# A change to a kernel

A Trainium2 kernel in raw Bass. Each change is traced through the code before it is run; then its result is given, and at the end why.

## The inputs

From the reference program:

~~~python
kernel_name = 'mk_sandwich_d1_jaxref_r8_b5ac5e'
~~~

The reference program's inputs, by name, type and shape:

~~~text
L0_attn_x: float32 [8, 256, 128]
L0_attn_Wq: float32 [128, 128]
L0_attn_bq: float32 [128]
L0_attn_Wk: float32 [128, 128]
L0_attn_bk: float32 [128]
L0_attn_Wv: float32 [128, 128]
L0_attn_bv: float32 [128]
L0_attn_q_conv: float32 [128, 4]
L0_attn_k_conv: float32 [128, 4]
L0_attn_v_conv: float32 [128, 4]
L0_attn_Wa: float32 [128, 16]
L0_attn_ba: float32 [16]
L0_attn_Wb: float32 [128, 16]
L0_attn_bb: float32 [16]
L0_attn_Wg: float32 [128, 128]
L0_attn_bg: float32 [128]
L0_attn_gn_scale: float32 [128]
L0_attn_gn_bias: float32 [128]
L0_attn_Wo: float32 [128, 128]
L0_attn_bo: float32 [128]
L0_ffn_norm_weight: float32 [128]
L0_ffn_router_weight: float32 [8, 128]
L0_ffn_gate_up_weight: float32 [8, 704, 128]
L0_ffn_down_weight: float32 [8, 128, 352]
L0_ffn_residual_alpha: float32 []
~~~

## The kernel

This version passes the check below. Parts that the changes do not touch are left out, as marked.

~~~python
import concourse.bass as bass
from concourse import mybir
from contextlib import ExitStack
F32 = mybir.dt.float32
I32 = mybir.dt.int32
ALU = mybir.AluOpType
ACT = mybir.ActivationFunctionType
AX = mybir.AxisListType
P = 128
B, S = 8, 256
H, D = 16, 8
NE, HID = 8, 352
C = 8
NH = 2
SH = S // NH
CH = SH // C
NC = S // C
T = B * S // P
G = 4
TG = T // G
N = TG * P
KW = 4
PAD = S + KW - 1
LN_EPS, GN_EPS, RMS_EPS, QK_EPS = 1e-5, 1e-5, 1e-6, 1e-6
HC = [(0, 128), (128, 128), (256, 96)]
NLOW = C * (C - 1) // 2
LOW = [sum(C - 1 - k for k in range(i)) for i in range(C)]
DB = 32
NB = S // DB
CB = DB // C
SLOTS = D + C
RING = 4
DL = D // 2
NT = (B * S * 2 + NE * (P - 1)) // P
ROW = P + 2
TPG = 4
XG = -(-NT // TPG)
SLOTS_DVE = [1, 3, 5, 7, 8, 9, 10, 11, 12]
class Steps:
    def __init__(self, eng, sem):
        self.eng, self.sem, self.n = eng, sem, 0
    def step(self, ins):
        ins.then_inc(self.sem, 1)
        self.n = self.n + 1
    def link(self, ins):
        self.step(ins)
        self.eng.wait_ge(self.sem, self.n)
    def wait(self):
        self.eng.wait_ge(self.sem, self.n)
def group(g):
    return g // 2, TG * (g % 2)
def out_product(eng, slots, s, n, qn, states, us, aq_low, aq_diag, signal):
    dst = slots[:, s].rearrange("p (c r) d -> p r c d", r=C)
    c0, c1 = n * CB, (n + 1) * CB
# ... lines 55 to 70 left out
def products(s):
    return 2 if D <= s < SLOTS - 1 else 1
def build(nc, x, Wq, bq, Wk, bk, Wv, bv, q_conv, k_conv, v_conv, Wa, ba, Wb, bb, Wg, bg,
          gn_scale, gn_bias, Wo, bo, norm_w, router_t, gu_t, down_t, res_alpha, conv_rows, head_mask, batch_mask, out):
    ctx = ExitStack()
    with ctx:
        def sb(name, shape):
            return ctx.enter_context(nc.sbuf_tensor(name, shape, F32))
        def sem(name):
            return ctx.enter_context(nc.semaphore(name))
        qkv_d = nc.dram_tensor("qkv_scratch", [NH, 3, B, P, SH], F32, kind="Internal").ap()
        ab_d = nc.dram_tensor("ab_scratch", [NH, 2, B, H, SH], F32, kind="Internal").ap()
        o_d = nc.dram_tensor("o_scratch", [NB, B, P, DB], F32, kind="Internal").ap()
        xs_d = nc.dram_tensor("routed_rows", [XG * TPG * P, ROW], F32, kind="Internal").ap()
        y_d = nc.dram_tensor("expert_rows", [2 * B * S + XG * TPG * P, P], F32, kind="Internal").ap()
# ... lines 86 to 99 left out
        ident = sb("ident", [P, P])
# ... lines 101 to 109 left out
        qs = sb("qs", [P, 2, 3, TG, P])
# ... lines 111 to 116 left out
        us = sb("us", [P, S, D])
        ring = sb("ring", [P, 2 * RING * C * D * (D + 1)])
        ws = ring[:, :].rearrange("p (c r d e) -> p c r d e", c=2 * RING, r=C, d=D)
        states = sb("states", [P, NC + 1, D * D])
        outer = sb("outer", [P, 2, D * D, C + 1])
        slots_buf = sb("slots_buf", [P, 8192])
# ... lines 123 to 136 left out
        rms = sb("rms", [P, T])
# ... lines 138 to 141 left out
        empty = sb("empty", [P, ROW])
        l_tri = sb("l_tri", [P, P])
        all_ones = sb("all_ones", [P, 2 * P])
        tile_no = sb("tile_no", [P, NT + 1])
        tile_e = sb("tile_e", [P, NT + 1])
        tile_cmp = sb("tile_cmp", [P, NT + 1, NE])
# ... lines 148 to 151 left out
        slot_f = sb("slot_f", [P, T, 2])
        slot_i = ctx.enter_context(nc.sbuf_tensor("slot_i", [P, T, 2], I32))
        tile_ei = ctx.enter_context(nc.sbuf_tensor("tile_ei", [P, NT + 1], I32))
        meta = sb("meta", [P, XG * TPG, 2])
        row_no = sb("row_no", [P, XG * TPG])
        past = sb("past", [P, XG * TPG])
        dest = ctx.enter_context(nc.sbuf_tensor("dest", [P, XG * TPG], I32))
# ... lines 159 to 162 left out
        r_s = sb("r_s", [P, 6, T])
# ... lines 164 to 166 left out
        TMP = (C - 1) * CH * D
# ... lines 168 to 176 left out
        h_all = kn[:, :, :].rearrange("p t d -> p (t d)").rearrange("p (i f) -> p i f", i=T)
        nm = [qs[:, :, :, :, :].rearrange("p a w j t -> p (a w j t)")[:, 0:T * ROW].rearrange("p (i f) -> p i f", i=T),
              states[:, :, :].rearrange("p c f -> p (c f)")[:, 0:T * ROW].rearrange("p (i f) -> p i f", i=T)]
        nm_all = us[:, :, :].rearrange("p t d -> p (t d)").rearrange("p (i f) -> p i f", i=T)
        xnT = qn[:, :, :].rearrange("p t d -> p (t d)")
        GU = 2 * HID
        o1, o2 = XG * TPG * P, XG * TPG * P + 2 * GU
        xgT = slots_buf[:, 0:o1]
        gu_cur = slots_buf[:, o1:o2].rearrange("p (k n) -> p k n", k=2)
        hidden = slots_buf[:, o2:o2 + 6 * P].rearrange("p (k n) -> p k n", k=2)
        down_cur = wx[:, :, :].rearrange("p t d -> p (t d)")[:, 0:6 * P].rearrange("p (k j n) -> p k j n", k=2, j=3)
        y_sb = wx[:, :, :].rearrange("p t d -> p (t d)")[:, 6 * P:8 * P].rearrange("p (k n) -> p k n", k=2)
        xg = us[:, :, :].rearrange("p t d -> p (t d)")[:, 0:2 * TPG * ROW].rearrange("p (k j f) -> p k j f", k=2, j=TPG)
# ... lines 190 to 192 left out
        banks = ctx.enter_context(nc.psum_tensor("banks", [P, 8, N], F32))
# ... lines 194 to 202 left out
        og_out = [sem(f"og_out{n}") for n in range(NB)]
# ... lines 204 to 208 left out
        xn_ready, xT_psum, xnT_ready = sem("xn_ready"), sem("xT_psum"), sem("xnT_ready")
# ... lines 210 to 225 left out
        empty_ready, rows_clear = sem("empty_ready"), sem("rows_clear")
        onehot_ready, rank_psum, slot_ready, id_ready = sem("onehot_ready"), sem("rank_psum"), sem("slot_ready"), sem("id_ready")
        nm_two_ready, weight_ready, sent = sem("nm_two_ready"), sem("weight_ready"), sem("rows_sent")
        xg_in = [sem(f"xg_in{k}") for k in range(2)]
        meta_ready, xgT_psum, xgT_ready = sem("meta_ready"), sem("xgT_psum"), sem("xgT_ready")
        gu_cur_ready, down_cur_ready = sem("gu_cur_ready"), sem("down_cur_ready")
        gu_psum, gate_done, hid_ready = sem("gu_psum"), sem("gate_done"), sem("hid_ready")
        down_psum, y_sb_ready = sem("down_psum"), sem("y_sb_ready")
        y_out = [sem(f"y_out{k}") for k in range(2)]
# ... lines 235 to 237 left out
        N_CONV, N_BIAS, N_EARLY, N_W = 4, 9, 3, 7
        x_v = x.rearrange("(b h p) f -> h p b f", h=NH, p=P)
        @block.sync
        def _(sp):
# ... lines 242 to 262 left out
            sp.wait_ge(empty_ready, 3)
            sp.dma_start(xs_d.rearrange("(j p) f -> p j f", p=P),
                         empty[:, :].unsqueeze(1).broadcast_to([P, XG * TPG, ROW])).then_inc(rows_clear, 16)
# ... lines 266 to 281 left out
            for n in range(NB):
                sp.wait_ge(og_sum, n + 1)
                sp.dma_start(o_d[n].rearrange("b (h d) t -> (b h) d t", h=H), og[:, n]).then_inc(og_out[n], 16)
                sp.wait_ge(og_out[n], 16)
                sp.dma_start(gT[:, n], o_d[n].rearrange("b p t -> p b t")).then_inc(gT_in, 16)
            for q, (h0, m) in enumerate(HC):
                sp.dma_start(down_w[0:m, :, q, :], down_t[:, h0:h0 + m, :].rearrange("e p n -> p e n")).then_inc(down_in, 16)
            sp.wait_ge(sent, 2 * T * 16)
            for k in range(XG):
                if k >= 2:
                    sp.wait_ge(xgT_psum, k - 1)
                    sp.wait_ge(meta_ready, k - 1)
                sp.dma_start(xg[:, k % 2], xs_d.rearrange("(j p) f -> p j f", p=P)[:, k * TPG:(k + 1) * TPG, :]
                             ).then_inc(xg_in[k % 2], 16)
            for k in range(2):
                sp.wait_ge(y_out[k], 16 * ((NT + 1 - k) // 2))
            for g in range(G):
                sp.dma_start(y_in[g], y_d[0:2 * B * S, :].rearrange("(i p k) f -> p i k f", p=P, k=2)[:, g * TG:(g + 1) * TG]
# ... lines 300 to 306 left out
        def _(act):
# ... lines 308 to 314 left out
            def squares(h):
                act.wait_ge(raw_in[h], 2 * 16)
                if h:
                    act.wait_ge(u_ready, h)
                nc.scalar.activation(square, raw[:, h, 0:2].rearrange("p w d t -> p (w d t)"),
                                     ACT.Square).then_inc(sq_ready, 1)
                act.wait_ge(ss_ready, h + 1)
                nc.scalar.activation(rn[:, :, :], ss[:, :, :], ACT.Sqrt).then_inc(root_ready, 1)
            def move_aq(h):
                act.wait_ge(qk_psum, h + 1)
                nc.scalar.copy(aq_low[:, :, h * CH:(h + 1) * CH],
                               banks[:, 6, 0:NLOW * CH].rearrange("p (m c) -> p m c", m=NLOW)).then_inc(aq_moved, 1)
                nc.scalar.copy(aq_diag[:, :, h * CH:(h + 1) * CH],
                               banks[:, 7, 0:C * CH].rearrange("p (m c) -> p m c", m=C)).then_inc(aq_moved, 1)
            def pad(g):
                h, b0 = group(g)
                act.wait_ge(xT_psum, g + 1)
                nc.scalar.copy(x_pad[:, b0:b0 + TG, KW - 1 + h * SH:KW - 1 + (h + 1) * SH],
                               banks[:, 0, :].rearrange("p (b t) -> p b t", b=TG)).then_inc(xnT_ready, 1)
# ... lines 334 to 395 left out
            for g in range(G):
# ... lines 397 to 399 left out
                for j in range(TG):
                    i = g * TG + j
                    nc.scalar.activation(xn[:, g % 2, j, :], banks[:, 4 + g, j * P:(j + 1) * P], ACT.Identity,
                                         scale=rstd[:, i:i + 1], bias=shift[:, i:i + 1]).then_inc(ln_ready, 1)
            act.wait_ge(w_in, N_W * 16)
            for g in range(G):
                tl = slice(g * TG, (g + 1) * TG)
                act.wait_ge(xn_ready, (G + g + 1) * TG)
                nc.scalar.copy(nm[1][:, tl, 0:P], nm[0][:, tl, 0:P]).then_inc(nm_two_ready, 1)
                act.wait_ge(xT_psum, G + g + 1)
                nc.scalar.activation(xnT[:, g * N:(g + 1) * N], banks[:, g, :], ACT.Copy,
                                     scale=normw_sb[:, 0:1]).then_inc(xnT_ready, 1)
            act.wait_ge(exp_in, 1)
            nc.scalar.activation(r_b[:, :, :], r_a[:, :, :], ACT.Exp).then_inc(exp_done, 1)
            for k in range(XG):
                act.wait_ge(xgT_psum, k + 1)
                nc.scalar.activation(xgT[:, k * N:(k + 1) * N], banks[:, 7 * (k % 2), :], ACT.Copy,
                                     scale=normw_sb[:, 0:1]).then_inc(xgT_ready, 1)
            def gate(j, k, first=False):
                act.wait_ge(gu_psum, j + 1)
                if not first:
                    act.wait_ge(down_psum, j - 1)
                nc.scalar.activation(hidden[:, k, :], banks[:, 1 + k, 0:3 * P], ACT.Silu).then_inc(gate_done, 1)
            def result(j, k, sent_rows=None):
                act.wait_ge(down_psum, j + 1)
                if sent_rows is not None:
                    act.wait_ge(y_out[k], sent_rows)
                nc.scalar.activation(y_sb[:, k, :], banks[:, 5 + k, 0:P], ACT.Copy,
                                     scale=meta[:, bass.ds(j, 1), 1]).then_inc(y_sb_ready, 1)
            act.wait_ge(meta_ready, XG)
            gate(0, 0, True)
            gate(1, 1, True)
            result(0, 0)
            gate(2, 0)
            result(1, 1)
            with act.Fori(0, (NT - 3) // 2) as it:
                gate(it * 2 + 3, 1)
                result(it * 2 + 2, 0, it * 16 + 16)
                gate(it * 2 + 4, 0)
                result(it * 2 + 3, 1, it * 16 + 16)
# ... lines 440 to 447 left out
        def _(pool):
# ... lines 449 to 452 left out
            gp.affine_select(out=ident[:, :], in_=ident[:, :], compare_op=ALU.not_equal, fill=1.0, base=0,
                             pattern=[[-1, P]], channel_multiplier=1).then_inc(const_ready, 1)
            gp.memset(x_pad[:, :, 0:KW - 1], 0.0).then_inc(const_ready, 1)
            gp.memset(empty[:, 0:P], 0.0).then_inc(empty_ready, 1)
            gp.memset(empty[:, P + 1:ROW], 0.0).then_inc(empty_ready, 1)
            gp.memset(empty[:, P:P + 1], float(2 * B * S)).then_inc(empty_ready, 1)
            def root(n):
                pool.wait_ge(var_ready, n + 1)
                k = (n % G) * TG
                gp.tensor_tensor(rstd[:, k:k + TG], mv[:, k:k + TG, 1], mhalf[:, :], ALU.pow).then_inc(rstd_ready, 1)
            root(0)
            root(1)
            gp.memset(states[:, 0, 0:D * DL], 0.0).then_inc(scan, 1)
            gp.memset(states[:, 0, D * DL:D * D], 0.0).then_inc(scan, 1)
            gp.iota(ranks[:, :], pattern=[[-1, NE]], base=NE, channel_multiplier=0,
                    allow_small_or_imprecise_dtypes=True).then_inc(const_ready, 1)
            gp.memset(all_ones[:, :], 1.0).then_inc(const_ready, 1)
            own.step(gp.memset(zeros[:, :], 0.0))
            own.step(gp.iota(row_no[:, :], pattern=[[P, XG * TPG]], base=0, channel_multiplier=1,
                             allow_small_or_imprecise_dtypes=True))
            own.step(gp.memset(l_tri[:, :], 1.0))
            gp.iota(tile_no[:, :], pattern=[[1, NT + 1]], base=0, channel_multiplier=0,
                    allow_small_or_imprecise_dtypes=True).then_inc(const_ready, 1)
            root(2)
            root(3)
            own.wait()
            gp.affine_select(out=l_tri[:, :], in_=l_tri[:, :], compare_op=ALU.is_gt, fill=0.0, base=0,
                             pattern=[[1, P]], channel_multiplier=-1).then_inc(const_ready, 1)
            k4 = kn[:, :, :].rearrange("p (c r) e -> p r c e", r=C)
            q4 = qn[:, :, :].rearrange("p (c r) e -> p r c e", r=C)
# ... lines 483 to 541 left out
            for g in range(G):
                pool.wait_ge(rms_in, g + 1)
                k = g * TG
                gp.tensor_tensor(rms[:, k:k + TG], rms[:, k:k + TG], mhalf[:, :], ALU.pow).then_inc(rms_ready, 1)
            for k in range(2):
                pool.wait_ge(og_out[NB - 1], 16)
                gp.iota(nm[k][:, :, P], pattern=[[2 * P, T]], base=k, channel_multiplier=2,
                        allow_small_or_imprecise_dtypes=True).then_inc(id_ready, 1)
            pool.wait_ge(rows_clear, 16)
            pool.wait_ge(xn_ready, 2 * G * TG)
            pool.wait_ge(nm_two_ready, G)
            pool.wait_ge(id_ready, 2)
            pool.wait_ge(weight_ready, 2)
            pool.wait_ge(slot_ready, 1)
            for i in range(T):
                for k in range(2):
                    gp.indirect_dma_start(
                        out=xs_d, out_offset=bass.IndirectOffsetOnAxis(ap=slot_i[:, i, k:k + 1], axis=0),
                        in_=nm[k][:, i, :], in_offset=None).then_inc(sent, 16)
            for k in range(XG):
                pool.wait_ge(xg_in[k % 2], 16 * (k // 2 + 1))
                gp.tensor_copy(meta[:, k * TPG:(k + 1) * TPG, :], xg[:, k % 2, :, P:ROW]).then_inc(meta_ready, 1)
            pool.wait_ge(meta_ready, XG)
            own.link(gp.tensor_scalar(past[:, :], meta[:, :, 0], float(2 * B * S), None, ALU.is_ge))
            own.link(gp.tensor_tensor(past[:, :], past[:, :], row_no[:, :], ALU.mult))
            own.link(gp.tensor_tensor(past[:, :], past[:, :], meta[:, :, 0], ALU.add))
            own.link(gp.tensor_copy(dest[:, :], past[:, :]))
            for j in range(NT):
                k = j % 2
                pool.wait_ge(y_sb_ready, j + 1)
                gp.indirect_dma_start(out=y_d, out_offset=bass.IndirectOffsetOnAxis(ap=dest[:, j:j + 1], axis=0),
                                      in_=y_sb[:, k, :], in_offset=None).then_inc(y_out[k], 16)
# ... lines 574 to 576 left out
        def _(dve):
# ... lines 578 to 580 left out
            def statistics(g, src):
                for j in range(TG):
                    own.step(v.bn_stats(stats[:, g * TG + j, :], src(j)))
                own.wait()
                for j in range(TG):
                    own.step(v.bn_aggr(mv[:, g * TG + j, :], stats[:, g * TG + j, :]))
                own.wait()
                k = slice(g * TG, (g + 1) * TG)
                v.tensor_scalar(mv[:, k, 1], mv[:, k, 1], LN_EPS, None, ALU.add).then_inc(var_ready, 1)
            def await_root():
                roots[0] += 1
                dve.wait_ge(rstd_ready, roots[0])
            def scale_shift(g):
                await_root()
                k = slice(g * TG, (g + 1) * TG)
                v.scalar_tensor_tensor(shift[:, k], mv[:, k, 0], -1.0, rstd[:, k], ALU.mult, ALU.mult).then_inc(shift_ready, 1)
# ... lines 597 to 612 left out
            def ln_in(g):
                h, b0 = group(g)
                k = g * TG
                dve.wait_ge(x_in[g], 16)
                statistics(g, lambda j: x_bh[:, b0 + j, h, :])
                await_root()
                if g >= 2:
                    dve.wait_ge(xT_psum, g - 1)
                for j in range(TG):
                    v.tensor_scalar(xn[:, g % 2, j, :], x_bh[:, b0 + j, h, :], mv[:, k + j, 0:1], rstd[:, k + j:k + j + 1],
                                    ALU.subtract, ALU.mult).then_inc(xn_ready, 1)
            def edges(g):
                for w in range(3):
                    dve.wait_ge(proj_psum, 5 * g + w + 1)
                    for t in range(KW - 1):
                        col = banks[:, 1 + w, :].rearrange("p (b t) -> p b t", b=TG)[:, :, t]
                        v.tensor_scalar(col, col, conv_b[:, w, KW - 2 - t:KW - 1 - t], None,
                                        ALU.subtract).then_inc(edge_ready, 1)
# ... lines 631 to 774 left out
            for g in range(G):
                dve.wait_ge(rms_ready, g + 1)
                for j in range(TG):
                    i = g * TG + j
                    v.tensor_scalar(nm[0][:, i, 0:P], h_all[:, i, :], rms[:, i:i + 1], None, ALU.mult).then_inc(xn_ready, 1)
# ... lines 780 to 805 left out
            for k in (2, 3):
                own.step(v.tensor_tensor(r_s[:, k, :], r_s[:, k, :], r_s[:, 4, :], ALU.mult))
            own.wait()
            for k in range(2):
                v.tensor_copy(nm[k][:, :, P + 1], r_s[:, 2 + k, :]).then_inc(weight_ready, 1)
            flat = lambda a: a[:, :, :, :].rearrange("p e i k -> p (e i k)")
            dve.wait_ge(rank_psum, 1)
            prefix, total = banks[:, 5, 0:2 * P], banks[:, 6, 0:2 * P]
            own.link(v.tensor_tensor_scan(flat(incl), all_ones[:, :], total, 0.0, ALU.mult, ALU.add))
# ... lines 815 to 821 left out
            own.link(v.tensor_scalar(tiles, tiles, 8388608.0, None, ALU.add))
            own.link(v.tensor_scalar(tiles, tiles, 8388608.0, None, ALU.subtract))
# ... lines 824 to 831 left out
            v.tensor_copy(slot_i[:, :, :], slot_f[:, :, :]).then_inc(slot_ready, 1)
# ... lines 833 to 837 left out
            def expert(j):
                return dve.value_load(tile_ei[0:1, bass.ds(j, 1)], min_val=0, max_val=NE - 1)
            def copy_gu(j, k, e):
                v.tensor_scalar(gu_cur[:, k, :], gu_w[:, bass.ds(e, 1), :].rearrange("p a n -> p (a n)"), 1.0, None,
                                ALU.mult).then_inc(gu_cur_ready, 1)
            def copy_down(j, k, e):
                v.tensor_scalar(down_cur[:, k].rearrange("p j n -> p (j n)"),
                                down_w[:, bass.ds(e, 1)].rearrange("p a j n -> p (a j n)"), 1.0, None,
                                ALU.mult).then_inc(down_cur_ready, 1)
            def hide(j, k):
                dve.wait_ge(gate_done, j + 1)
                v.tensor_tensor(hidden[:, k, :], hidden[:, k, :], banks[:, 3 + k, 0:3 * P], ALU.mult).then_inc(hid_ready, 1)
# ... lines 850 to 887 left out
        def _(pe):
            mm = nc.tensor.matmul
            pe.wait_ge(const_ready, 2)
            def transpose(g):
                pe.wait_ge(xn_ready, (g + 1) * TG)
                if g:
                    pe.wait_ge(xnT_ready, g)
                for j in range(TG):
                    ins = nc.tensor.transpose(banks[:, 0, j * P:(j + 1) * P], xn[:, g % 2, j, :], ident[:, :])
                ins.then_inc(xT_psum, 1)
            def sum_qk(h):
                pe.wait_ge(qk_ready, C * (h + 1))
                if h:
                    pe.wait_ge(aq_moved, 2 * h)
                for m0, m1, bank in ((0, NLOW, 6), (NLOW, NLOW + C, 7)):
                    for e in range(D):
                        ins = mm(banks[:, bank, 0:(m1 - m0) * CH], ident[:, :], qk[:, m0:m1, :, e],
                                 start=(e == 0), stop=(e == D - 1))
                ins.then_inc(qk_psum, 1)
# ... lines 907 to 954 left out
            for g in range(G):
                for j in range(TG):
# ... lines 957 to 959 left out
                    ins = mm(dst, yT[:, i // NH, (i % NH) * P:(i % NH + 1) * P], w_o[:, :], start=True, stop=True)
                ins.then_inc(wo_psum, 1)
            for g in range(G):
                pe.wait_ge(xn_ready, (G + g + 1) * TG)
                for j in range(TG):
                    ins = nc.tensor.transpose(banks[:, g, j * P:(j + 1) * P], nm[0][:, g * TG + j, 0:P], ident[:, :])
                ins.then_inc(xT_psum, 1)
            pe.wait_ge(xnT_ready, 2 * G)
            for i in range(T):
                ins = mm(banks[:, 4, i * NE:(i + 1) * NE], xnT[:, i * P:(i + 1) * P], w_router[:, :], start=True, stop=True)
            ins.then_inc(logit_psum, 1)
            pe.wait_ge(onehot_ready, 2)
            pe.wait_ge(const_ready, 6)
            oh = onehot[:, :, :, :].rearrange("p e i k -> p (e i k)")
            mm(banks[:, 5, 0:2 * P], l_tri[:, :], oh, start=True, stop=True)
            mm(banks[:, 6, 0:2 * P], all_ones[:, 0:P], oh, start=True, stop=True).then_inc(rank_psum, 1)
            for k in range(2):
                for bank in (1 + k, 3 + k):
                    mm(banks[:, bank, 0:3 * P], zeros[:, :], oh[:, 0:1].broadcast_to([P, 3 * P]), start=True, stop=True)
            for k in range(XG):
                pe.wait_ge(xg_in[k % 2], 16 * (k // 2 + 1))
                if k >= 2:
                    pe.wait_ge(xgT_ready, k - 1)
                for j in range(TPG):
                    ins = nc.tensor.transpose(banks[:, 7 * (k % 2), j * P:(j + 1) * P], xg[:, k % 2, j, 0:P], ident[:, :])
                ins.then_inc(xgT_psum, 1)
            pe.wait_ge(xgT_ready, XG)
            def gate_up(j, k, first=False):
                pe.wait_ge(gu_cur_ready, j + 1)
                if not first:
                    pe.wait_ge(hid_ready, j - 1)
                rhs = xgT[:, bass.ds(j * P, P)]
                for bank, at in ((1 + k, 0), (3 + k, HID)):
                    for q, (h0, m) in enumerate(HC):
                        ins = mm(banks[0:m, bank, q * P:(q + 1) * P], gu_cur[:, k, at + h0:at + h0 + m], rhs,
                                 start=True, stop=True)
                ins.then_inc(gu_psum, 1)
            def down(j, k, first=False):
                pe.wait_ge(down_cur_ready, j + 1)
                pe.wait_ge(hid_ready, j + 1)
                if not first:
                    pe.wait_ge(y_sb_ready, j - 1)
                for q, (_, m) in enumerate(HC):
                    ins = mm(banks[:, 5 + k, 0:P], hidden[0:m, k, q * P:(q + 1) * P], down_cur[0:m, k, q, :],
                             start=(q == 0), stop=(q == 2))
                ins.then_inc(down_psum, 1)
            gate_up(0, 0, True)
            gate_up(1, 1, True)
            down(0, 0, True)
            gate_up(2, 0)
            down(1, 1, True)
            with pe.Fori(0, (NT - 3) // 2) as it:
                for k in (1, 0):
                    j = it * 2 + (3 if k else 4)
                    gate_up(j, k)
                    down(j - 1, 1 - k)
            down(NT - 1, 0)
_INS = ['L0_attn_x', 'L0_attn_Wq', 'L0_attn_bq', 'L0_attn_Wk', 'L0_attn_bk', 'L0_attn_Wv', 'L0_attn_bv',
# ... lines 1018 to 1021 left out
def kernel(**inputs):
# ... lines 1023 to 1034 left out
    for name in _INS:
        a = _np.ascontiguousarray(laid[name])
        arrays[f"in_{name}_dram"] = a
        args.append(nc.dram_tensor(f"in_{name}_dram", a.shape, _mybir.dt.from_np(a.dtype), kind="ExternalInput").ap())
# ... lines 1039 to 1043 left out
    for name, a in masks.items():
        arrays[f"in_{name}_dram"] = a
        args.append(nc.dram_tensor(f"in_{name}_dram", a.shape, _mybir.dt.from_np(a.dtype), kind="ExternalInput").ap())
    res = nc.dram_tensor("out_0_dram", (B * S, P), F32, kind="ExternalOutput").ap()
# ... lines 1048 to 1051 left out
~~~

## The check

Each version is built for the chip and then run in the instruction-level simulator with its race detector on. The run must end, and the outputs must be finite and agree with the reference within bounds. A version can fail by a data race, a semaphore race, a deadlock, NaN or inf, wrong values, a read of memory that it has not written, or a refusal by the build. The simulator fills memory that was never written with NaN and refuses most reads of bytes that still belong to an earlier tile.

## Change 1, to the kernel above

~~~diff
--- before.py
+++ after.py
@@ -32,9 +32,7 @@
 RING = 4
 DL = D // 2
 NT = (B * S * 2 + NE * (P - 1)) // P
-ROW = P + 2
-TPG = 4
-XG = -(-NT // TPG)
+RG = 4
 SLOTS_DVE = [1, 3, 5, 7, 8, 9, 10, 11, 12]
 class Steps:
     def __init__(self, eng, sem):
@@ -81,8 +79,8 @@
         qkv_d = nc.dram_tensor("qkv_scratch", [NH, 3, B, P, SH], F32, kind="Internal").ap()
         ab_d = nc.dram_tensor("ab_scratch", [NH, 2, B, H, SH], F32, kind="Internal").ap()
         o_d = nc.dram_tensor("o_scratch", [NB, B, P, DB], F32, kind="Internal").ap()
-        xs_d = nc.dram_tensor("routed_rows", [XG * TPG * P, ROW], F32, kind="Internal").ap()
-        y_d = nc.dram_tensor("expert_rows", [2 * B * S + XG * TPG * P, P], F32, kind="Internal").ap()
+        nm_d = nc.dram_tensor("expert_inputs", [B * S, P], F32, kind="Internal").ap()
+        y_d = nc.dram_tensor("expert_rows", [2 * B * S + NT * P, P], F32, kind="Internal").ap()
         w_proj = sb("w_proj", [P, 4, P])
         w_tap = sb("w_tap", [P, 3, KW, P])
         w_ab = sb("w_ab", [P, 2 * H])
@@ -139,23 +137,28 @@
         gn_s = sb("gn_s", [P, 8])
         gn_rhs = sb("gn_rhs", [P, 2, B])
         gn_ab = sb("gn_ab", [P, 2, B])
-        empty = sb("empty", [P, ROW])
         l_tri = sb("l_tri", [P, P])
         all_ones = sb("all_ones", [P, 2 * P])
-        tile_no = sb("tile_no", [P, NT + 1])
+        col_no = sb("col_no", [P, P])
+        token_no = sb("token_no", [P, T, 2])
+        past_no = sb("past_no", [P, NT])
         tile_e = sb("tile_e", [P, NT + 1])
+        tile_no = col_no[:, 0:NT + 1]
         tile_cmp = sb("tile_cmp", [P, NT + 1, NE])
         onehot = sb("onehot", [P, NE, T, 2])
         incl = sb("incl", [P, NE, T, 2])
         place = sb("place", [P, NE, T, 2])
         r_e = sb("r_e", [P, 6, NE])
+        weight = sb("weight", [P, T, 2])
         slot_f = sb("slot_f", [P, T, 2])
-        slot_i = ctx.enter_context(nc.sbuf_tensor("slot_i", [P, T, 2], I32))
         tile_ei = ctx.enter_context(nc.sbuf_tensor("tile_ei", [P, NT + 1], I32))
-        meta = sb("meta", [P, XG * TPG, 2])
-        row_no = sb("row_no", [P, XG * TPG])
-        past = sb("past", [P, XG * TPG])
-        dest = ctx.enter_context(nc.sbuf_tensor("dest", [P, XG * TPG], I32))
+        tile_of = sb("tile_of", [P, T, 2])
+        row_of = sb("row_of", [P, T, 2])
+        dest_f = sb("dest_f", [P, NT])
+        src_f = sb("src_f", [P, NT])
+        row_w = sb("row_w", [P, NT])
+        dest = ctx.enter_context(nc.sbuf_tensor("dest", [P, NT], I32))
+        src = ctx.enter_context(nc.sbuf_tensor("src", [P, NT], I32))
         r_a = sb("r_a", [P, T, NE])
         r_b = sb("r_b", [P, T, NE])
         r_one = sb("r_one", [P, T, NE])
@@ -175,18 +178,21 @@
         gT = slots_buf[:, SLOTS * DB * D:SLOTS * DB * D + B * S].rearrange("p (n b t) -> p n b t", n=NB, b=B)
         yT = wx[:, :, :].rearrange("p t d -> p (t d)").rearrange("p (b t) -> p b t", b=B)
         h_all = kn[:, :, :].rearrange("p t d -> p (t d)").rearrange("p (i f) -> p i f", i=T)
-        nm = [qs[:, :, :, :, :].rearrange("p a w j t -> p (a w j t)")[:, 0:T * ROW].rearrange("p (i f) -> p i f", i=T),
-              states[:, :, :].rearrange("p c f -> p (c f)")[:, 0:T * ROW].rearrange("p (i f) -> p i f", i=T)]
+        nm = qs[:, :, :, :, :].rearrange("p a w j t -> p (a w j t)")[:, 0:T * P].rearrange("p (i f) -> p i f", i=T)
         nm_all = us[:, :, :].rearrange("p t d -> p (t d)").rearrange("p (i f) -> p i f", i=T)
         xnT = qn[:, :, :].rearrange("p t d -> p (t d)")
         GU = 2 * HID
-        o1, o2 = XG * TPG * P, XG * TPG * P + 2 * GU
-        xgT = slots_buf[:, 0:o1]
-        gu_cur = slots_buf[:, o1:o2].rearrange("p (k n) -> p k n", k=2)
-        hidden = slots_buf[:, o2:o2 + 6 * P].rearrange("p (k n) -> p k n", k=2)
+        FT = 2 * T
+        row_hot = slots_buf[:, 0:FT * P].rearrange("p (c r) -> p c r", c=FT)
+        tile_hot = slots_buf[:, FT * P:FT * (P + 2 * NT)].rearrange("p (c w t) -> p c w t", c=FT, w=2)
+        o1 = FT * (P + 2 * NT)
+        hidden = slots_buf[:, o1:o1 + 6 * P].rearrange("p (k n) -> p k n", k=2)
+        states_flat = states[:, :, :].rearrange("p c f -> p (c f)")
+        xgT = states_flat[:, 0:2 * P].rearrange("p (k n) -> p k n", k=2)
+        gu_cur = states_flat[:, 2 * P:2 * P + 2 * GU].rearrange("p (k n) -> p k n", k=2)
         down_cur = wx[:, :, :].rearrange("p t d -> p (t d)")[:, 0:6 * P].rearrange("p (k j n) -> p k j n", k=2, j=3)
         y_sb = wx[:, :, :].rearrange("p t d -> p (t d)")[:, 6 * P:8 * P].rearrange("p (k n) -> p k n", k=2)
-        xg = us[:, :, :].rearrange("p t d -> p (t d)")[:, 0:2 * TPG * ROW].rearrange("p (k j f) -> p k j f", k=2, j=TPG)
+        xg = us[:, :, :].rearrange("p t d -> p (t d)")[:, 0:RG * P].rearrange("p (k f) -> p k f", k=RG)
         y_in = [m.rearrange("p (j k f) -> p j k f", j=TG, k=2) for m in (
             gateT[:, :, :].rearrange("p b t -> p (b t)")[:, 0:2 * N], gateT[:, :, :].rearrange("p b t -> p (b t)")[:, 2 * N:4 * N],
             xnT[:, 0:2 * N], xnT[:, 2 * N:4 * N])]
@@ -223,11 +229,13 @@
         shift_ready, ln_ready = sem("shift_ready"), sem("ln_ready")
         rms_in, rms_ready = sem("rms_in"), sem("rms_ready")
         logit_psum, exp_in, exp_done = sem("logit_psum"), sem("exp_in"), sem("exp_done")
-        empty_ready, rows_clear = sem("empty_ready"), sem("rows_clear")
-        onehot_ready, rank_psum, slot_ready, id_ready = sem("onehot_ready"), sem("rank_psum"), sem("slot_ready"), sem("id_ready")
-        nm_two_ready, weight_ready, sent = sem("nm_two_ready"), sem("weight_ready"), sem("rows_sent")
-        xg_in = [sem(f"xg_in{k}") for k in range(2)]
-        meta_ready, xgT_psum, xgT_ready = sem("meta_ready"), sem("xgT_psum"), sem("xgT_ready")
+        onehot_ready, rank_psum, tables_ready = sem("onehot_ready"), sem("rank_psum"), sem("tables_ready")
+        nm_out, at_ready, tile_hot_ready = sem("nm_out"), sem("at_ready"), sem("tile_hot_ready")
+        one_tile_ready, numbers_ready = sem("one_tile_ready"), sem("numbers_ready")
+        row_hot_ready, rows_psum = sem("row_hot_ready"), sem("rows_psum")
+        src_ready, dest_ready, row_w_ready = sem("src_ready"), sem("dest_ready"), sem("row_w_ready")
+        xg_in = [sem(f"xg_in{k}") for k in range(RG)]
+        xgT_psum, xgT_ready = sem("xgT_psum"), sem("xgT_ready")
         gu_cur_ready, down_cur_ready = sem("gu_cur_ready"), sem("down_cur_ready")
         gu_psum, gate_done, hid_ready = sem("gu_psum"), sem("gate_done"), sem("hid_ready")
         down_psum, y_sb_ready = sem("down_psum"), sem("y_sb_ready")
@@ -260,9 +268,6 @@
             sp.dma_start(alpha_sb[:, :], res_alpha.partition_broadcast(P)).then_inc(w_in, 16)
             sp.dma_start(h_mask[:, :], head_mask).then_inc(row_in, 16)
             sp.dma_start(b_mask[:, :], batch_mask).then_inc(row_in, 16)
-            sp.wait_ge(empty_ready, 3)
-            sp.dma_start(xs_d.rearrange("(j p) f -> p j f", p=P),
-                         empty[:, :].unsqueeze(1).broadcast_to([P, XG * TPG, ROW])).then_inc(rows_clear, 16)
             for g in range(G):
                 h, b0 = group(g)
                 for w in range(3):
@@ -286,13 +291,10 @@
                 sp.dma_start(gT[:, n], o_d[n].rearrange("b p t -> p b t")).then_inc(gT_in, 16)
             for q, (h0, m) in enumerate(HC):
                 sp.dma_start(down_w[0:m, :, q, :], down_t[:, h0:h0 + m, :].rearrange("e p n -> p e n")).then_inc(down_in, 16)
-            sp.wait_ge(sent, 2 * T * 16)
-            for k in range(XG):
-                if k >= 2:
-                    sp.wait_ge(xgT_psum, k - 1)
-                    sp.wait_ge(meta_ready, k - 1)
-                sp.dma_start(xg[:, k % 2], xs_d.rearrange("(j p) f -> p j f", p=P)[:, k * TPG:(k + 1) * TPG, :]
-                             ).then_inc(xg_in[k % 2], 16)
+            for g in range(G):
+                sp.wait_ge(xn_ready, (G + g + 1) * TG)
+                sp.dma_start(nm_d.rearrange("(i p) f -> p i f", p=P)[:, g * TG:(g + 1) * TG],
+                             nm[:, g * TG:(g + 1) * TG, :]).then_inc(nm_out, 16)
             for k in range(2):
                 sp.wait_ge(y_out[k], 16 * ((NT + 1 - k) // 2))
             for g in range(G):
@@ -403,17 +405,16 @@
                                          scale=rstd[:, i:i + 1], bias=shift[:, i:i + 1]).then_inc(ln_ready, 1)
             act.wait_ge(w_in, N_W * 16)
             for g in range(G):
-                tl = slice(g * TG, (g + 1) * TG)
-                act.wait_ge(xn_ready, (G + g + 1) * TG)
-                nc.scalar.copy(nm[1][:, tl, 0:P], nm[0][:, tl, 0:P]).then_inc(nm_two_ready, 1)
                 act.wait_ge(xT_psum, G + g + 1)
                 nc.scalar.activation(xnT[:, g * N:(g + 1) * N], banks[:, g, :], ACT.Copy,
                                      scale=normw_sb[:, 0:1]).then_inc(xnT_ready, 1)
             act.wait_ge(exp_in, 1)
             nc.scalar.activation(r_b[:, :, :], r_a[:, :, :], ACT.Exp).then_inc(exp_done, 1)
-            for k in range(XG):
-                act.wait_ge(xgT_psum, k + 1)
-                nc.scalar.activation(xgT[:, k * N:(k + 1) * N], banks[:, 7 * (k % 2), :], ACT.Copy,
+            def rows(j, k, first=False):
+                act.wait_ge(xgT_psum, j + 1)
+                if not first:
+                    act.wait_ge(gu_psum, j - 1)
+                nc.scalar.activation(xgT[:, k, :], banks[:, 7 * k, 0:P], ACT.Copy,
                                      scale=normw_sb[:, 0:1]).then_inc(xgT_ready, 1)
             def gate(j, k, first=False):
                 act.wait_ge(gu_psum, j + 1)
@@ -425,18 +426,28 @@
                 if sent_rows is not None:
                     act.wait_ge(y_out[k], sent_rows)
                 nc.scalar.activation(y_sb[:, k, :], banks[:, 5 + k, 0:P], ACT.Copy,
-                                     scale=meta[:, bass.ds(j, 1), 1]).then_inc(y_sb_ready, 1)
-            act.wait_ge(meta_ready, XG)
+                                     scale=row_w[:, bass.ds(j, 1)]).then_inc(y_sb_ready, 1)
+            rows(0, 0, True)
+            rows(1, 1, True)
             gate(0, 0, True)
+            rows(2, 0)
             gate(1, 1, True)
+            act.wait_ge(row_w_ready, 1)
             result(0, 0)
+            rows(3, 1)
             gate(2, 0)
             result(1, 1)
-            with act.Fori(0, (NT - 3) // 2) as it:
-                gate(it * 2 + 3, 1)
-                result(it * 2 + 2, 0, it * 16 + 16)
-                gate(it * 2 + 4, 0)
-                result(it * 2 + 3, 1, it * 16 + 16)
+            with act.Fori(0, (NT - 5) // 2) as it:
+                for k in (1, 0):
+                    j = it * 2 + (3 if k else 4)
+                    rows(j + 1, 1 - k)
+                    gate(j, k)
+                    result(j - 1, 1 - k, it * 16 + 16)
+            rows(NT - 1, 0)
+            gate(NT - 2, 1)
+            result(NT - 3, 0, 16 * ((NT - 3) // 2))
+            gate(NT - 1, 0)
+            result(NT - 2, 1, 16 * ((NT - 3) // 2))
             result(NT - 1, 0, 16 * (NT // 2))
             for g in range(G):
                 act.wait_ge(shift_ready, G + g + 1)
@@ -453,9 +464,6 @@
             gp.affine_select(out=ident[:, :], in_=ident[:, :], compare_op=ALU.not_equal, fill=1.0, base=0,
                              pattern=[[-1, P]], channel_multiplier=1).then_inc(const_ready, 1)
             gp.memset(x_pad[:, :, 0:KW - 1], 0.0).then_inc(const_ready, 1)
-            gp.memset(empty[:, 0:P], 0.0).then_inc(empty_ready, 1)
-            gp.memset(empty[:, P + 1:ROW], 0.0).then_inc(empty_ready, 1)
-            gp.memset(empty[:, P:P + 1], float(2 * B * S)).then_inc(empty_ready, 1)
             def root(n):
                 pool.wait_ge(var_ready, n + 1)
                 k = (n % G) * TG
@@ -468,11 +476,13 @@
                     allow_small_or_imprecise_dtypes=True).then_inc(const_ready, 1)
             gp.memset(all_ones[:, :], 1.0).then_inc(const_ready, 1)
             own.step(gp.memset(zeros[:, :], 0.0))
-            own.step(gp.iota(row_no[:, :], pattern=[[P, XG * TPG]], base=0, channel_multiplier=1,
-                             allow_small_or_imprecise_dtypes=True))
             own.step(gp.memset(l_tri[:, :], 1.0))
-            gp.iota(tile_no[:, :], pattern=[[1, NT + 1]], base=0, channel_multiplier=0,
+            gp.iota(col_no[:, :], pattern=[[1, P]], base=0, channel_multiplier=0,
                     allow_small_or_imprecise_dtypes=True).then_inc(const_ready, 1)
+            gp.iota(token_no[:, :, :], pattern=[[2 * P, T], [1, 2]], base=1, channel_multiplier=2,
+                    allow_small_or_imprecise_dtypes=True).then_inc(tables_ready, 1)
+            gp.iota(past_no[:, :], pattern=[[P, NT]], base=2 * B * S + 1, channel_multiplier=1,
+                    allow_small_or_imprecise_dtypes=True).then_inc(tables_ready, 1)
             root(2)
             root(3)
             own.wait()
@@ -543,34 +553,26 @@
                 pool.wait_ge(rms_in, g + 1)
                 k = g * TG
                 gp.tensor_tensor(rms[:, k:k + TG], rms[:, k:k + TG], mhalf[:, :], ALU.pow).then_inc(rms_ready, 1)
-            for k in range(2):
-                pool.wait_ge(og_out[NB - 1], 16)
-                gp.iota(nm[k][:, :, P], pattern=[[2 * P, T]], base=k, channel_multiplier=2,
-                        allow_small_or_imprecise_dtypes=True).then_inc(id_ready, 1)
-            pool.wait_ge(rows_clear, 16)
-            pool.wait_ge(xn_ready, 2 * G * TG)
-            pool.wait_ge(nm_two_ready, G)
-            pool.wait_ge(id_ready, 2)
-            pool.wait_ge(weight_ready, 2)
-            pool.wait_ge(slot_ready, 1)
-            for i in range(T):
-                for k in range(2):
-                    gp.indirect_dma_start(
-                        out=xs_d, out_offset=bass.IndirectOffsetOnAxis(ap=slot_i[:, i, k:k + 1], axis=0),
-                        in_=nm[k][:, i, :], in_offset=None).then_inc(sent, 16)
-            for k in range(XG):
-                pool.wait_ge(xg_in[k % 2], 16 * (k // 2 + 1))
-                gp.tensor_copy(meta[:, k * TPG:(k + 1) * TPG, :], xg[:, k % 2, :, P:ROW]).then_inc(meta_ready, 1)
-            pool.wait_ge(meta_ready, XG)
-            own.link(gp.tensor_scalar(past[:, :], meta[:, :, 0], float(2 * B * S), None, ALU.is_ge))
-            own.link(gp.tensor_tensor(past[:, :], past[:, :], row_no[:, :], ALU.mult))
-            own.link(gp.tensor_tensor(past[:, :], past[:, :], meta[:, :, 0], ALU.add))
-            own.link(gp.tensor_copy(dest[:, :], past[:, :]))
-            for j in range(NT):
-                k = j % 2
-                pool.wait_ge(y_sb_ready, j + 1)
-                gp.indirect_dma_start(out=y_d, out_offset=bass.IndirectOffsetOnAxis(ap=dest[:, j:j + 1], axis=0),
-                                      in_=y_sb[:, k, :], in_offset=None).then_inc(y_out[k], 16)
+            pool.wait_ge(one_tile_ready, 1)
+            gp.tensor_tensor(tile_hot[:, :, 0, :], tile_hot[:, :, 1, :],
+                             token_no[:, :, :].rearrange("p i k -> p (i k)").unsqueeze(2).broadcast_to([P, FT, NT]),
+                             ALU.mult).then_inc(numbers_ready, 1)
+            pool.wait_ge(nm_out, G * 16)
+            pool.wait_ge(src_ready, 1)
+            for j in range(NT + RG - 1):
+                if j < NT:
+                    if j >= RG:
+                        pool.wait_ge(xgT_psum, j - RG + 1)
+                    gp.indirect_dma_start(out=xg[:, j % RG, :], out_offset=None, in_=nm_d,
+                                          in_offset=bass.IndirectOffsetOnAxis(ap=src[:, j:j + 1], axis=0)
+                                          ).then_inc(xg_in[j % RG], 16)
+                i = j - (RG - 1)
+                if i >= 0:
+                    if i == 0:
+                        pool.wait_ge(dest_ready, 1)
+                    pool.wait_ge(y_sb_ready, i + 1)
+                    gp.indirect_dma_start(out=y_d, out_offset=bass.IndirectOffsetOnAxis(ap=dest[:, i:i + 1], axis=0),
+                                          in_=y_sb[:, i % 2, :], in_offset=None).then_inc(y_out[i % 2], 16)
             for g in range(G):
                 root(3 * G + g)
         @block.vector
@@ -776,7 +778,7 @@
                 dve.wait_ge(rms_ready, g + 1)
                 for j in range(TG):
                     i = g * TG + j
-                    v.tensor_scalar(nm[0][:, i, 0:P], h_all[:, i, :], rms[:, i:i + 1], None, ALU.mult).then_inc(xn_ready, 1)
+                    v.tensor_scalar(nm[:, i, :], h_all[:, i, :], rms[:, i:i + 1], None, ALU.mult).then_inc(xn_ready, 1)
             dve.wait_ge(logit_psum, 1)
             dve.wait_ge(const_ready, 6)
             lg = banks[:, 4, 0:T * NE].rearrange("p (i e) -> p i e", e=NE)
@@ -804,10 +806,8 @@
             own.link(v.tensor_scalar(alpha_sb[:, :], alpha_sb[:, :], -0.5, 2.0, ALU.max, ALU.min))
             own.link(v.tensor_scalar(r_s[:, 4, :], r_s[:, 4, :], alpha_sb[:, 0:1], None, ALU.mult))
             for k in (2, 3):
-                own.step(v.tensor_tensor(r_s[:, k, :], r_s[:, k, :], r_s[:, 4, :], ALU.mult))
+                own.step(v.tensor_tensor(weight[:, :, k - 2], r_s[:, k, :], r_s[:, 4, :], ALU.mult))
             own.wait()
-            for k in range(2):
-                v.tensor_copy(nm[k][:, :, P + 1], r_s[:, 2 + k, :]).then_inc(weight_ready, 1)
             flat = lambda a: a[:, :, :, :].rearrange("p e i k -> p (e i k)")
             dve.wait_ge(rank_psum, 1)
             prefix, total = banks[:, 5, 0:2 * P], banks[:, 6, 0:2 * P]
@@ -829,7 +829,26 @@
                                      shift_e.unsqueeze(2).broadcast_to([P, NE, 2 * T]), ALU.add))
             own.link(v.tensor_tensor(flat(place), flat(place), flat(onehot), ALU.mult))
             own.link(v.tensor_reduce(slot_f[:, :, :], place[:, :, :, :].rearrange("p e i k -> p i k e"), AX.X, ALU.add))
-            v.tensor_copy(slot_i[:, :, :], slot_f[:, :, :]).then_inc(slot_ready, 1)
+            flat_ik = lambda a: a[:, :, :].rearrange("p i k -> p (i k)")
+            own.link(v.tensor_scalar(tile_of[:, :, :], slot_f[:, :, :], 1.0 / P, (1.0 - P) / (2 * P), ALU.mult, ALU.add))
+            own.link(v.tensor_scalar(tile_of[:, :, :], tile_of[:, :, :], 8388608.0, None, ALU.add))
+            own.link(v.tensor_scalar(tile_of[:, :, :], tile_of[:, :, :], 8388608.0, None, ALU.subtract))
+            v.scalar_tensor_tensor(row_of[:, :, :], tile_of[:, :, :], -float(P), slot_f[:, :, :],
+                                   ALU.mult, ALU.add).then_inc(at_ready, 2)
+            dve.wait_ge(tables_ready, 2)
+            dve.wait_ge(at_ready, 2)
+            wide = [P, FT, NT]
+            v.tensor_tensor(tile_hot[:, :, 1, :], tile_no[:, 0:NT].unsqueeze(1).broadcast_to(wide),
+                            flat_ik(tile_of).unsqueeze(2).broadcast_to(wide), ALU.is_equal).then_inc(one_tile_ready, 1)
+            for q in range(4):
+                c0, c1 = q * FT // 4, (q + 1) * FT // 4
+                v.tensor_tensor(row_hot[:, c0:c1, :], col_no[:, :].unsqueeze(1).broadcast_to([P, c1 - c0, P]),
+                                flat_ik(row_of)[:, c0:c1].unsqueeze(2).broadcast_to([P, c1 - c0, P]),
+                                ALU.is_equal).then_inc(row_hot_ready, 1)
+                if q == 1:
+                    dve.wait_ge(numbers_ready, 1)
+                    v.tensor_tensor(tile_hot[:, :, 1, :], tile_hot[:, :, 1, :],
+                                    flat_ik(weight).unsqueeze(2).broadcast_to(wide), ALU.mult).then_inc(tile_hot_ready, 1)
             own.link(v.tensor_tensor(tile_cmp[:, :, :], tile_no[:, :].unsqueeze(2).broadcast_to([P, NT + 1, NE]),
                                      last.unsqueeze(1).broadcast_to([P, NT + 1, NE]), ALU.is_ge))
             own.link(v.tensor_reduce(tile_e[:, :], tile_cmp[:, :, :], AX.X, ALU.add))
@@ -837,6 +856,18 @@
             own.link(v.tensor_copy(tile_ei[:, :], tile_e[:, :]))
             def expert(j):
                 return dve.value_load(tile_ei[0:1, bass.ds(j, 1)], min_val=0, max_val=NE - 1)
+            dve.wait_ge(rows_psum, 1)
+            number, row_weight = banks[:, 7, 0:NT], banks[:, 7, NT:2 * NT]
+            own.link(v.tensor_scalar(src_f[:, :], number, 0.5, -0.75, ALU.mult, ALU.add))
+            own.link(v.tensor_scalar(src_f[:, :], src_f[:, :], 8388608.0, None, ALU.add))
+            own.link(v.tensor_scalar(src_f[:, :], src_f[:, :], 8388608.0, 0.0, ALU.subtract, ALU.max))
+            v.tensor_copy(src[:, :], src_f[:, :]).then_inc(src_ready, 1)
+            v.tensor_copy(row_w[:, :], row_weight).then_inc(row_w_ready, 1)
+            own.link(v.tensor_scalar(dest_f[:, :], number, 8388608.0, None, ALU.add))
+            own.link(v.tensor_scalar(dest_f[:, :], dest_f[:, :], 8388608.0, None, ALU.subtract))
+            own.link(v.scalar_tensor_tensor(src_f[:, :], dest_f[:, :], 0.0, past_no[:, :], ALU.is_equal, ALU.mult))
+            own.link(v.scalar_tensor_tensor(dest_f[:, :], dest_f[:, :], -1.0, src_f[:, :], ALU.add, ALU.add))
+            v.tensor_copy(dest[:, :], dest_f[:, :]).then_inc(dest_ready, 1)
             def copy_gu(j, k, e):
                 v.tensor_scalar(gu_cur[:, k, :], gu_w[:, bass.ds(e, 1), :].rearrange("p a n -> p (a n)"), 1.0, None,
                                 ALU.mult).then_inc(gu_cur_ready, 1)
@@ -962,7 +993,7 @@
             for g in range(G):
                 pe.wait_ge(xn_ready, (G + g + 1) * TG)
                 for j in range(TG):
-                    ins = nc.tensor.transpose(banks[:, g, j * P:(j + 1) * P], nm[0][:, g * TG + j, 0:P], ident[:, :])
+                    ins = nc.tensor.transpose(banks[:, g, j * P:(j + 1) * P], nm[:, g * TG + j, :], ident[:, :])
                 ins.then_inc(xT_psum, 1)
             pe.wait_ge(xnT_ready, 2 * G)
             for i in range(T):
@@ -976,19 +1007,25 @@
             for k in range(2):
                 for bank in (1 + k, 3 + k):
                     mm(banks[:, bank, 0:3 * P], zeros[:, :], oh[:, 0:1].broadcast_to([P, 3 * P]), start=True, stop=True)
-            for k in range(XG):
-                pe.wait_ge(xg_in[k % 2], 16 * (k // 2 + 1))
-                if k >= 2:
-                    pe.wait_ge(xgT_ready, k - 1)
-                for j in range(TPG):
-                    ins = nc.tensor.transpose(banks[:, 7 * (k % 2), j * P:(j + 1) * P], xg[:, k % 2, j, 0:P], ident[:, :])
-                ins.then_inc(xgT_psum, 1)
-            pe.wait_ge(xgT_ready, XG)
+            pe.wait_ge(tile_hot_ready, 1)
+            pe.wait_ge(numbers_ready, 1)
+            for c in range(FT):
+                if c % (FT // 4) == 0:
+                    pe.wait_ge(row_hot_ready, c // (FT // 4) + 1)
+                ins = mm(banks[:, 7, 0:2 * NT], row_hot[:, c, :], tile_hot[:, c].rearrange("p w t -> p (w t)"),
+                         start=(c == 0), stop=(c == FT - 1))
+            ins.then_inc(rows_psum, 1)
+            def turn(j, k, slot, loads, first=False):
+                pe.wait_ge(xg_in[slot], loads)
+                if not first:
+                    pe.wait_ge(xgT_ready, j - 1)
+                nc.tensor.transpose(banks[:, 7 * k, 0:P], xg[:, slot, :], ident[:, :]).then_inc(xgT_psum, 1)
             def gate_up(j, k, first=False):
                 pe.wait_ge(gu_cur_ready, j + 1)
+                pe.wait_ge(xgT_ready, j + 1)
                 if not first:
                     pe.wait_ge(hid_ready, j - 1)
-                rhs = xgT[:, bass.ds(j * P, P)]
+                rhs = xgT[:, k, :]
                 for bank, at in ((1 + k, 0), (3 + k, HID)):
                     for q, (h0, m) in enumerate(HC):
                         ins = mm(banks[0:m, bank, q * P:(q + 1) * P], gu_cur[:, k, at + h0:at + h0 + m], rhs,
@@ -1003,16 +1040,27 @@
                     ins = mm(banks[:, 5 + k, 0:P], hidden[0:m, k, q * P:(q + 1) * P], down_cur[0:m, k, q, :],
                              start=(q == 0), stop=(q == 2))
                 ins.then_inc(down_psum, 1)
+            pe.wait_ge(dest_ready, 1)
+            turn(0, 0, 0, 16, True)
+            turn(1, 1, 1, 16, True)
             gate_up(0, 0, True)
+            turn(2, 0, 2, 16)
             gate_up(1, 1, True)
             down(0, 0, True)
+            turn(3, 1, 3, 16)
             gate_up(2, 0)
             down(1, 1, True)
-            with pe.Fori(0, (NT - 3) // 2) as it:
-                for k in (1, 0):
-                    j = it * 2 + (3 if k else 4)
+            with pe.Fori(0, (NT - 3) // RG - 1) as it:
+                for q in range(RG):
+                    j, k = it * RG + (3 + q), (3 + q) % 2
+                    turn(j + 1, 1 - k, q, it * 16 + 32)
                     gate_up(j, k)
                     down(j - 1, 1 - k)
+            for j in range(NT - RG, NT):
+                if j + 1 < NT:
+                    turn(j + 1, (j + 1) % 2, (j + 1) % RG, 16 * ((j + 1) // RG + 1))
+                gate_up(j, j % 2)
+                down(j - 1, (j - 1) % 2)
             down(NT - 1, 0)
 _INS = ['L0_attn_x', 'L0_attn_Wq', 'L0_attn_bq', 'L0_attn_Wk', 'L0_attn_bk', 'L0_attn_Wv', 'L0_attn_bv',
         'L0_attn_q_conv', 'L0_attn_k_conv', 'L0_attn_v_conv', 'L0_attn_Wa', 'L0_attn_ba', 'L0_attn_Wb', 'L0_attn_bb',
~~~

### Trace

1. The diff, hunk by hunk.
- Constants: `ROW`, `TPG`, `XG` go and `RG = 4` enters.
- DRAM: `xs_d` goes, `nm_d` [2048,128] enters, `y_d` becomes 4096 + NT*P rows.
- SBUF: `empty`, `slot_i`, `meta`, `row_no`, `past` go. `col_no` (with `tile_no` as a view), `token_no`, `past_no`, `weight`, `tile_of`, `row_of`, `dest_f`, `src_f`, `row_w`, `src` enter.
- Views: `row_hot`, `tile_hot`, `hidden` lie in `slots_buf`; `xgT`, `gu_cur` in `states`; `xg` in `us`.
- Semaphores are replaced by new ones, and `xg_in` becomes four.
- SP stores `nm` to `nm_d`. ACT gets `rows`. Pool gets gathers interleaved with scatters.
- DVE gets one-hot tables and number decoding. PE gets 32 accumulating matmuls in bank 7 and `turn`.

2. Sizes. NT = 5112//128 = 39, T = 16, FT = 32. `row_hot` takes 0:4096, `tile_hot` 4096:6592 and `hidden` 6592:7360, inside 8192. `states` has 33*64 = 2112 floats, and `xgT` plus `gu_cur` take 256 + 1408 = 1664. `xg` takes 512 of 2048, and `nm` takes 2048 of 3072. The matmul output is 78 columns, one bank. All fit.

3. Are the constants counted right? `const_ready` loses no increment, since the `tile_no` iota becomes the `col_no` iota. `token_no` and `past_no` each add 1 to `tables_ready`, and DVE waits for 2. The removed `row_no` step was counted by `own.n` in Python, so `own.wait()` adjusts. `empty_ready` and `rows_clear` lose both their increments and their waits.

4. PE rounds. The prologue turns tiles 0 to 3 and runs gate_up 0, 1, 2 and down 0, 1. `pe.Fori(0, (NT - 3) // RG - 1)` is 8 trips.
- it=0, q=0: j=3, turn(4), slot 0, loads 32. Gather 4 is the second on slot 0.
- it=4, q=2: j=21, turn(22), slot 2, loads 96 = 16*(22//4+1).
- it=7, q=3: j=34, turn(35), slot 3, loads 144 = 16*9.
The tail does j=35..38 with turns 36..38, then down(38). Every tile appears once.

5. ACT rounds. 17 trips run j=3..36. it=0 gives rows(4), gate(3), result(2,0,16), and scatter 0 makes `y_out[0]` 16. it=8, k=0: j=20, result(19,1,144), and scatter 17 is the ninth odd one, 144. After the loop come rows(38), result(36,0,288) with scatter 34 the 18th even one, result(37,1,288), and result(38,0,304) with scatter 36 the 19th. These agree.

6. Can PE, ACT and Pool lock? Pool issues gather j after scatter j-4, which needs `y_sb_ready` j-3, hence result(j-4). PE has finished down(j-3) before turn(j). ACT reaches result(j-4) after rows(j-2) and gate(j-3), which need turn(j-2) and gate_up(j-3), both earlier on PE. For j=4: result(0) needs down(0), rows(2) and gate(1), all before turn(4). No cycle among these three.

7. Are buffers reused safely? Slot j%4 of `xg` waits `xgT_psum` j-3, which is turn(j-4). Bank 7*k waits `xgT_ready` j-1, which is rows(j-2). `xgT[:, k]` waits `gu_psum` j-1, which is gate_up(j-2). Each closes with the exact predecessor.

8. Bank 7 between decoding and turn(1). DVE reads `number, row_weight` there; PE passes `pe.wait_ge(dest_ready, 1)` before any turn. The `row_w` copy precedes the dest copy in DVE's queue, which the Trainium skill (PSUM page) calls strict FIFO, and two linked instructions lie between. That holds.

9. One-hot hand-off. DVE writes `tile_hot[..., 1, :]`, Pool waits `one_tile_ready` and writes plane 0, and DVE waits `numbers_ready` before the in-place multiply by `weight`. Pool's read of `token_no` is covered through DVE's wait on `tables_ready`. `then_inc(at_ready, 2)` is a compute increment of 2, met by a wait for 2; the Trainium skill's overview names 1 for compute semaphores. Whether the builder objects is not shown; the value itself matches.

10. Decoding `number`. It is 2t+k+1. With k=0, 0.5n-0.75 = t-0.25; with k=1, t+0.25; both round to t. For t=0, k=0: 8388607.75 ties to 8388608, giving 0. For n=0 the result is negative and `max` 0.0 makes it 0. Destinations are n-1, or 4096+128j+p for an empty row, at most 9087 < 9088. Good.

11. The same rounding in `tile_of`. x = slot/128 - 127/256. For slot 200 (tile 1, row 72): 1.5625 - 0.4961 = 1.066, rounds to 1. For slot 127: 0.9922 - 0.4961 = 0.4961, rounds to 0. What of slot 0? x = -0.4961. Adding 8388608.0 gives 8388607.504, which is below 2^23, where the fp32 spacing is 0.5, not 1. The nearest value is 8388607.5, and subtracting gives -0.5. No `max` follows here, unlike in step 10.

12. Extent. x < -0.25 holds for slot <= 31; slot 32 gives -0.2461, which rounds to 0. So slots 0..31 get `tile_of` = -0.5 and `row_of` = 64 + slot. Are these slots occupied? The lines forming `shift_e` are partly left out, but the passing kernel copied `slot_f` straight to `slot_i` as row index into rows starting at 0. `l_tri` with `is_gt` is an exclusive prefix, and `tile_e` counts experts from tile 0. The first non-empty expert therefore fills from slot 0.

13. Consequence. `tile_no` holds integers, so `is_equal` with -0.5 is 0 everywhere. Those assignments have an all-zero `tile_hot` row. Rows 0..31 of tile 0 get number 0 and weight 0, and their dest becomes 4096+p. The true rows 2t+k of `y_d` for up to 32 assignments are never scattered.

14. Who else writes those rows? `y_d` is Internal, and the only printed writer is the scatter. SP then loads `y_d[0:2 * B * S, :]` whole into `y_in`. Unwritten rows carry the simulator's NaN fill into that load.

15. Weighing. Pipeline counts, slots and banks close. The rounding fault does not depend on schedule: 32 routed rows are missing and their result rows are read unwritten. The forecast is NaN in the output path, with the unwritten read as its cause; a report of the read itself, or finite wrong values, are the lesser alternatives.

Verdict before the run: it produces NaN or inf (chance of passing: 12 in 100).

### Result

The version produced NaN or inf.

~~~text
NonfiniteError: expert_rows has 4096 nan elements, 3.125%
~~~

## Trying a fix

Steps 11 to 14 found it: `tile_of` is -0.5 for slots 0..31. The 4096 NaN elements are those 32 rows times 128 columns of `expert_rows`; 3.125% is 32 of the 1024 rows in one `y_in[g]` load.

~~~diff
--- before.py
+++ after.py
@@ -833,5 +833,5 @@
             own.link(v.tensor_scalar(tile_of[:, :, :], slot_f[:, :, :], 1.0 / P, (1.0 - P) / (2 * P), ALU.mult, ALU.add))
             own.link(v.tensor_scalar(tile_of[:, :, :], tile_of[:, :, :], 8388608.0, None, ALU.add))
-            own.link(v.tensor_scalar(tile_of[:, :, :], tile_of[:, :, :], 8388608.0, None, ALU.subtract))
+            own.link(v.tensor_scalar(tile_of[:, :, :], tile_of[:, :, :], 8388608.0, 0.0, ALU.subtract, ALU.max))
             v.scalar_tensor_tensor(row_of[:, :, :], tile_of[:, :, :], -float(P), slot_f[:, :, :],
                                    ALU.mult, ALU.add).then_inc(at_ready, 2)
~~~

The maximum with 0.0 turns -0.5 into tile 0 and leaves every other tile number alone, so slots 0..31 get `row_of` equal to the slot and their rows are scattered. `src_f` already uses the same form, and no semaphore count or buffer size changes. The remaining risk is a race or a wrong value after the `y_in` loads, which the NaN could have hidden. Chance of passing: 90 in 100.

The patched version passed the check.

The patched version passed, which confirms the rounding fault and shows no second fault behind it in the simulator; the patched version was not run on a chip. The patch cures the fault: slots 0 to 31 get tile 0 and `row_of` equal to the slot. It gives up no overlap and no part of the change. `src_f` already had its `max`, and `dest_f` rounds a number that is at least 0, so neither needs mending.

## Why change 1 failed

The rule is fp32 arithmetic: adding and subtracting 2^23 is sure to round to whole numbers only where the sum is at least 2^23, since just below it the spacing is 0.5. The Trainium skill's VectorE page gives FP32 compute. Before the change no `tile_of` existed: `slot_f` was copied straight to `slot_i`. On a chip (not run) the scatters would leave those 32 rows unwritten too, so the output would be computed from whatever that memory held.

The trace in hindsight. Steps 11 and 12 decided it. Step 8 has a false detail: it says "two linked instructions lie between" the `row_w` copy and the `dest` copy. There are four, two `tensor_scalar` and two `scalar_tensor_tensor`. Its conclusion stands.

Step 12 rested on left-out lines for `shift_e` and inferred that slots start at 0; the message's count supports that. Step 9's doubt about `then_inc(at_ready, 2)` is settled for build and simulator, since the patched version keeps that line. Step 14's unwritten rows of `y_d` and SP's load of them are confirmed by the message naming `expert_rows`.

To carry over. When a change reuses add-and-subtract rounding with 2^23 on a new quantity, compute its smallest value: if the sum falls below 2^23, a half can survive, and a later `is_equal` of that half against integers silently matches nothing.
